# A change to a kernel

A Trainium2 kernel in Tile for eight cores. Each change is traced through the code before it is run; then its result is given, and at the end why.

## The inputs

From the reference program:

~~~python
kernel_name = 'mk_conv_preact_d1_conv_nchw128_9bf02f'
def setup_float32(seed: int = 0):
    np.random.seed(seed)
    _w = jnp.asarray
    def _rec_inputs():
        import jax
        import jax.numpy as jnp
        _gk = jax.random.key(0)
        x = -0.000296 + 1 * jax.random.normal(jax.random.fold_in(_gk, 1), (160, 128, 32, 32), jnp.float32)
        return x
    x = _rec_inputs()
    def _L0_conv_setup():
        import jax, jax.numpy as jnp
        import numpy as np
        N = 5
        IN_CH = 128
        OUT_CH = 128
        K = 3
        STRIDE = 1
        PAD = 1
        RES_DENOS = (3.0, 5.0)
        def _ste_floor(v):
            return v + jax.lax.stop_gradient(jnp.floor(v) - v)
        key = jax.random.key(0)
        kx, ku = jax.random.split(key)
        D = IN_CH * OUT_CH * K * K
        x = jax.random.normal(kx, (160, IN_CH, 32, 32), dtype=jnp.float32)
        U = jax.random.normal(ku, (N, D), dtype=jnp.float32) * jnp.sqrt(2.0 / D).astype(jnp.float32)
        return {'x': x, 'U': U}
    _L0_conv_all = _L0_conv_setup()
    _L0_conv_in = {k: v for k, v in _L0_conv_all.items() if k in ('U', )}
    del _L0_conv_all
    return {
        "x": x,
        "L0_conv_U": _L0_conv_in["U"],
    }
def setup_inputs():
    return {k: jnp.asarray(v).astype(jnp.bfloat16) for k, v in setup_float32(0).items()}
~~~

## The kernel

This version passes the check below.

~~~python
import concourse.bass as bass
import concourse.tile as tile
from concourse import mybir
from concourse.libnrt import get_dma_mask_from_physical, logical_to_physical_core_id, PhysicalAddress
from concourse.masks import make_identity
BF = mybir.dt.bfloat16
F32 = mybir.dt.float32
ET = mybir.EngineType
ALU = mybir.AluOpType
ACTF = mybir.ActivationFunctionType
AX = mybir.AxisListType
N_ARMS = 256
COUNTS = (4, 4, 5, 5, 5)
SLOTS = 3
MAGIC = 1.5 * 2.0**23
AHEAD = 6
def input_shard_spec():
    return {}
POS = [(s, p) for s in range(5) for p in range(COUNTS[s])]
FIRST = [sum(COUNTS[:s]) for s in range(5)]
N_POS = len(POS)
def image_of(rank, j):
    s, p = POS[j]
    shared = 7 * COUNTS[s]
    q = shared + p if rank == 0 else 7 * p + rank - 1
    if shared > 32:
        q = 7 * p + rank - (1 if p < 4 else 2)
        if rank == 0 or p == 4 and rank == 1:
            return None
    if q >= 32:
        return None
    return 5 * q + s
OWN = sum(image_of(0, j) is not None for j in range(N_POS))
MSGS = [(j, h, 2 * j + h) for j in range(4) for h in range(2)]
MSGS += [(j, None, (1, 2, 4, 6, 8, 9)[j % 6]) for j in range(4, N_POS)]
N_SEM = 10
GROUPS = (((1,), (2,), (4,), (5, 6), (3,), (7,)), ((1, 2), (4, 5, 6), (3, 7)))
N_ARRIVED = len(GROUPS[0]) + len(GROUPS[1]) * (N_SEM - 1)
def groups_of(m):
    return GROUPS[min(m, 1)]
def sem_of(r, m):
    (g,) = [i for i, rs in enumerate(groups_of(m)) if r in rs]
    if m == 0:
        return g
    return len(GROUPS[0]) + g * (N_SEM - 1) + MSGS[m][2] - 1
def kernel(tc, ins, outs):
    nc = tc.nc
    x_d = ins["x"].rearrange("b c h w -> c b (h w)")
    u_d = ins["L0_conv_U"].rearrange("n (o k) -> n o k", o=128)
    u_flat = ins["L0_conv_U"].rearrange("n k -> (n k)")
    out_d = outs[0].rearrange("b c h w -> c b (h w)")
    share = 5 * 128 * 1152 // 8
    with (
        tc.sbuf_pool(name="keep", bufs=1) as keep,
        tc.sbuf_pool(name="work", bufs=3) as work,
        tc.psum_pool(name="ps_t", bufs=3) as ps_t,
        tc.psum_pool(name="ps_c", bufs=4) as ps_c,
        tc.psum_pool(name="ps_s", bufs=1) as ps_s,
        tc.manual_schedule(engines={ET.PE, ET.Activation, ET.DVE, ET.SP, ET.Pool}),
    ):
        recv = keep.tile([128, 7, SLOTS * 2048], BF, name="recv")
        every = keep.tile([2, 8, 1], F32, name="every")
        xt = [keep.tile([128, 2048], BF, name=f"x_{i}") for i in range((N_POS + 1) // 2)]
        def part(t, j, h=None):
            at = 1024 * (j % 2)
            return t[:, at : at + 1024] if h is None else t[:, at + 512 * h : at + 512 * h + 512]
        def xs(j, h=None):
            return part(xt[j // 2], j, h)
        ut = [keep.tile([128, 1152], BF, name=f"u_{s}") for s in range(5)]
        wt = [keep.tile([128, 9, 128], BF, name=f"w_{s}") for s in range(5)]
        xp = [keep.tile([128, 34, 34], BF, name=f"xp_{i}") for i in range(4)]
        piece = keep.tile([128, share // 128], BF, name="piece")
        with tc.collective(
            replica_groups=[list(range(8))],
            shared_outs=[recv[:], every[:]],
            sems=N_ARRIVED + SLOTS + 1,
        ) as cc:
            arrived = lambda r, m: cc.sems[sem_of(r, m)]
            ack = cc.sems[N_ARRIVED : N_ARRIVED + SLOTS]
            every_sem = cc.sems[N_ARRIVED + SLOTS]
            def load(items, ranged=False, eng=nc.sync):
                for arm in tc.SwitchCoreId([eng.engine], n=N_ARMS):
                    r = arm.logical % 8
                    if ranged:
                        mine = u_flat[r * share : (r + 1) * share].rearrange("(p f) -> p f", p=128)
                        nc.sync.dma_start(out=piece[:], in_=mine)
                    for it in items:
                        if isinstance(it, tuple):
                            if r:
                                eng.dma_start(out=ut[it[1]][:], in_=u_d[it[1]])
                        elif image_of(r, it) is not None:
                            eng.dma_start(out=xs(it), in_=x_d[:, image_of(r, it), :])
            def target(it):
                return ut[it[1]][:] if isinstance(it, tuple) else xs(it)
            def gate(it):
                if it in scarce:
                    nc.vector.memset(target(it).bitcast(F32), 0.0)
                else:
                    nc.vector.memset(target(it)[:, :2], 0.0)
            load([0], ranged=True)
            nc.sync.dma_start(out=ut[0][:], in_=u_d[0])
            load([1])
            nc.sync.dma_start(out=ut[1][:], in_=u_d[1])
            warm = keep.tile([128, 512], BF, name="warm")
            nc.vector.memset(warm[:], 0.0)
            ones2 = keep.tile([2, 128], BF, name="ones2")
            nc.vector.memset(ones2[:], 1.0)
            half = keep.tile([128, 1], F32, name="half")
            nc.vector.memset(half[:], -0.5 + 2.0**-20)
            eps = keep.tile([128, 1], F32, name="eps")
            nc.vector.memset(eps[:], 1e-5)
            gmask = keep.tile([128, 128], F32, name="gmask")
            nc.vector.memset(gmask[:], 0.25)
            for t in xp:
                nc.vector.memset(t[:, 0:34:33, :], 0.0)
                nc.vector.memset(t[:, :, 0:34:33], 0.0)
            ident = keep.tile([128, 128], BF, name="ident")
            make_identity(nc, ident[:])
            ident15 = keep.tile([128, 128], BF, name="ident15")
            nc.vector.tensor_scalar(out=ident15[:], in0=ident[:], scalar1=15.0, scalar2=None, op0=ALU.mult)
            g3 = gmask[:].rearrange("p (g k) -> p g k", k=4)
            nc.gpsimd.affine_select(
                out=g3, in_=g3, pattern=[[-4, 32], [0, 4]], compare_op=ALU.is_ge,
                fill=0.0, base=0, channel_multiplier=1,
            )
            nc.gpsimd.affine_select(
                out=g3, in_=g3, pattern=[[4, 32], [0, 4]], compare_op=ALU.is_ge,
                fill=0.0, base=3, channel_multiplier=-1,
            )
            folds = [keep.tile([128, 360], BF, name=f"fold_{i}") for i in range(2)]
            part_mask = {}
            for n in (384, 512):
                part_mask[n] = keep.tile([128, 128], F32, name=f"gmask_{n}")
                nc.gpsimd.tensor_scalar(
                    out=part_mask[n][:], in0=gmask[:], scalar1=n / 1024, scalar2=0.0, op0=ALU.mult, op1=ALU.add
                )
            nc.gpsimd.memset(ut[2][:].bitcast(F32), 0.0)
            root = keep.tile([128, 1], F32, name="root")
            nc.scalar.activation(out=root[:], in_=eps[:], func=ACTF.Sqrt)
            def warm_up(n):
                for _ in range(n):
                    pd = ps_c.tile([128, 512], F32, name="ps")
                    nc.tensor.matmul(pd[:], lhsT=warm[:, :128], rhs=warm[:], start=True, stop=True)
            u3 = [u[:].rearrange("p (i t) -> p i t", t=9) for u in ut]
            turned, scaled = {}, {}
            def w_turn(s, c):
                pw = ps_t.tile([128, 3, 128], F32, name="pw")
                for t in range(3):
                    nc.tensor.matmul(pw[:, t, :], lhsT=u3[s][:, :, 3 * c + t], rhs=ident15[:], start=True, stop=True)
                turned[s, c] = pw
            def w_scale(s, a, b, on_dve=False):
                tf = work.tile([128, b - a, 128], F32, name="tf")
                src = turned[s, a // 3][:, a % 3 : a % 3 + b - a, :]
                if on_dve:
                    nc.vector.tensor_scalar(
                        out=tf[:], in0=src, scalar1=inv[:], scalar2=half[:], op0=ALU.mult, op1=ALU.add
                    )
                else:
                    nc.scalar.activation(out=tf[:], in_=src, func=ACTF.Identity, bias=half[:], scale=inv[:])
                scaled[s, a] = tf
            def w_round(s, a, b):
                first = max(k for t, k in scaled if t == s and k <= a)
                tf = scaled[s, first]
                nc.vector.tensor_scalar(
                    out=wt[s][:, a:b, :], in0=tf[:, a - first : b - first, :], scalar1=MAGIC, scalar2=-MAGIC, op0=ALU.add, op1=ALU.add
                )
            def bn(j, mv, i):
                st = work.tile([128, 2, 6], F32, name="st")
                for h in range(2):
                    nc.vector.bn_stats(out=st[:, h, :], in_=xs(j, h))
                nc.vector.bn_aggr(out=mv[:, i, :], in_=st[:])
                nc.vector.scalar_tensor_tensor(
                    out=mv[:, i, 1:2], in0=mv[:, i, 0:1], scalar=mv[:, i, 0:1], in1=mv[:, i, 1:2],
                    op0=ALU.mult, op1=ALU.add,
                )
            def spread(mv, n):
                pg = ps_s.tile([128, n, 2], F32, name="pt")
                nc.tensor.matmul(pg[:], lhsT=gmask[:], rhs=mv[:], start=True, stop=True)
                return pg
            junk = keep.tile([128, 1024], BF, name="junk")
            def sums(src, mv, i):
                n = src.shape[1]
                for k, func, scale in ((0, ACTF.Identity, 1.0 / 1024), (1, ACTF.Square, 1.0 / 32)):
                    nc.scalar.activation(
                        out=junk[:, :n], in_=src, func=func, scale=scale, accum_out=mv[:, i, k : k + 1]
                    )
            def group_mean(pg, n):
                gm = work.tile([128, n, 2], F32, name="gm")
                nc.vector.tensor_copy(out=gm[:], in_=pg[:])
                return gm
            def deviation(gm, n):
                var = work.tile([128, n], F32, name="var")
                for i in range(n):
                    nc.vector.scalar_tensor_tensor(
                        out=var[:, i : i + 1], in0=gm[:, i, 0:1], scalar=gm[:, i, 0:1], in1=gm[:, i, 1:2],
                        op0=ALU.mult, op1=ALU.subtract,
                    )
                nc.vector.tensor_scalar(
                    out=var[:], in0=var[:], scalar1=0.0, scalar2=-1.0, op0=ALU.min, op1=ALU.mult
                )
                std = work.tile([128, n], F32, name="std")
                nc.scalar.activation(out=std[:], in_=var[:], func=ACTF.Sqrt, bias=eps[:])
                return gm, std
            def scale_bias(gm, std, n):
                rstd = work.tile([128, n], F32, name="rstd")
                nc.vector.reciprocal(out=rstd[:], in_=std[:])
                nb = work.tile([128, n], F32, name="nb")
                nc.vector.scalar_tensor_tensor(
                    out=nb[:], in0=gm[:, :, 0], scalar=-1.0, in1=rstd[:], op0=ALU.mult, op1=ALU.mult
                )
                return [(rstd[:, i : i + 1], nb[:, i : i + 1]) for i in range(n)]
            def normalise(j, ab):
                nc.scalar.activation(
                    out=xp[j % len(xp)][:, 1:33, 1:33], in_=xs(j).rearrange("p (h w) -> p h w", w=32),
                    func=ACTF.Identity, bias=ab[1], scale=ab[0],
                )
            warm_up(8)
            mm = keep.tile([128, 2], BF, name="mm")
            for i, op in enumerate((ALU.max, ALU.min)):
                nc.vector.tensor_tensor(out=folds[i][:], in0=piece[:, :360], in1=piece[:, 360:], op=op)
            for i, op in enumerate((ALU.max, ALU.min)):
                nc.vector.tensor_reduce(out=mm[:, i : i + 1], in_=folds[i][:], axis=AX.X, op=op, negate=i == 1)
            nc.gpsimd.tensor_copy(out=xs(2)[:, :1], in_=mm[:, 1:2])
            def bn_part(j, src):
                st = keep.tile([128, 6], F32, name=f"st{j}")
                nc.vector.bn_stats(out=st[:], in_=src)
                return st
            st0 = bn_part(0, xs(0)[:, 640:])
            pt = ps_c.tile([2, 128], F32, name="ps")
            nc.tensor.matmul(pt[:], lhsT=mm[:], rhs=ident[:], start=True, stop=True)
            rm = keep.tile([2, 1], F32, name="rm")
            nc.vector.tensor_reduce(out=rm[:], in_=pt[:], axis=AX.X, op=ALU.max)
            cc.remote_dma_broadcast_einops(every[:], rm[:], remote_sem=every_sem, repeat="R p f -> S p R f")
            cc.wait_inc(every_sem, 16, acquire=[every[:]])
            scarce = [j for j in range(N_POS) if any(image_of(r, j) is None for r in range(8))] + [("u", 3), ("u", 4)]
            def clear(n):
                for _ in range(n):
                    nc.gpsimd.memset(target(scarce.pop(0)).bitcast(F32), 0.0)
            load(range(2, 6))
            load([6, 7], eng=nc.gpsimd)
            def bn_moments(st, j):
                mv = keep.tile([128, 1, 2], F32, name=f"mv{j}")
                nc.vector.bn_aggr(out=mv[:, 0, :], in_=st[:])
                nc.vector.scalar_tensor_tensor(
                    out=mv[:, 0, 1:2], in0=mv[:, 0, 0:1], scalar=mv[:, 0, 0:1], in1=mv[:, 0, 1:2],
                    op0=ALU.mult, op1=ALU.add,
                )
                return mv
            def spread_parts(act, dve, n):
                pg = ps_s.tile([128, 1, 2], F32, name="pt")
                nc.tensor.matmul(pg[:], lhsT=gmask[:], rhs=act[:], start=True, stop=False)
                nc.tensor.matmul(pg[:], lhsT=part_mask[n][:], rhs=dve[:], start=False, stop=True)
                return pg
            def square_up(src, mv, i, ks):
                n = src.shape[1]
                for k in ks:
                    nc.scalar.activation(
                        out=junk[:, :n], in_=src, func=(ACTF.Identity, ACTF.Square)[k], scale=(1.0 / 1024, 1.0 / 32)[k],
                        accum_out=mv[:, i, k : k + 1],
                    )
            act0 = keep.tile([128, 1, 2], F32, name="act0")
            act1 = keep.tile([128, 1, 2], F32, name="act1")
            def rows(j, a, b):
                return (
                    xp[j % len(xp)][:, 1 + a : 1 + b, 1:33],
                    xs(j)[:, 32 * a : 32 * b].rearrange("p (h w) -> p h w", w=32),
                )
            def act_rows(j, a, b, scale, bias):
                dst, src = rows(j, a, b)
                nc.scalar.activation(out=dst, in_=src, func=ACTF.Identity, bias=bias, scale=scale)
            square_up(xs(0)[:, :640], act0, 0, (0, 1))
            square_up(xs(1, 1), act1, 0, (0, 1))
            dve0 = bn_moments(st0, 0)
            st1 = bn_part(1, xs(1, 0))
            for c in range(2):
                w_turn(0, c)
            pg0 = spread_parts(act0, dve0, 384)
            w_turn(0, 2)
            warm_up(1)
            mean0 = keep.tile([128, 1], F32, name="mean0")
            nc.vector.tensor_copy(out=mean0[:], in_=pg0[:, 0, 0:1])
            top = keep.tile([2, 1], BF, name="top")
            nc.vector.tensor_reduce(out=top[:], in_=every[:].rearrange("p r f -> p (r f)"), axis=AX.X, op=ALU.max)
            pr = ps_c.tile([128, 1], F32, name="ps")
            nc.tensor.matmul(pr[:], lhsT=ones2[:], rhs=top[:], start=True, stop=True)
            warm_up(2)
            dve1 = keep.tile([128, 1, 2], F32, name="dve1")
            nc.vector.bn_aggr(out=dve1[:, 0, :], in_=st1[:])
            msq0 = keep.tile([128, 1], F32, name="msq0")
            nc.vector.scalar_tensor_tensor(
                out=msq0[:], in0=mean0[:], scalar=mean0[:], in1=eps[:], op0=ALU.mult, op1=ALU.subtract
            )
            nc.vector.scalar_tensor_tensor(
                out=dve1[:, 0, 1:2], in0=dve1[:, 0, 0:1], scalar=dve1[:, 0, 0:1], in1=dve1[:, 0, 1:2],
                op0=ALU.mult, op1=ALU.add,
            )
            var0 = keep.tile([128, 1], F32, name="var0")
            nc.vector.scalar_tensor_tensor(
                out=var0[:], in0=pg0[:, 0, 1:2], scalar=msq0[:], in1=eps[:], op0=ALU.subtract, op1=ALU.max
            )
            std0 = keep.tile([128, 1], F32, name="std0")
            nc.scalar.activation(out=std0[:], in_=var0[:], func=ACTF.Sqrt)
            inv = keep.tile([128, 1], F32, name="inv")
            nc.vector.reciprocal(out=inv[:], in_=pr[:])
            for c in range(3):
                w_scale(0, 3 * c, 3 * c + 3)
            pg1 = spread_parts(act1, dve1, 512)
            warm_up(3)
            rstd0 = keep.tile([128, 1], F32, name="rstd0")
            nc.vector.reciprocal(out=rstd0[:], in_=std0[:])
            def dve_rows(a, b):
                dst, src = rows(0, a, b)
                nc.vector.tensor_scalar(
                    out=dst, in0=src, scalar1=mean0[:], scalar2=rstd0[:], op0=ALU.subtract, op1=ALU.mult
                )
            dve_rows(0, 13)
            w_round(0, 0, 1)
            w_round(0, 1, 3)
            w_round(0, 3, 6)
            gm1 = group_mean(pg1, 1)
            nb0 = keep.tile([128, 1], F32, name="nb0")
            nc.vector.scalar_tensor_tensor(
                out=nb0[:], in0=mean0[:], scalar=-1.0, in1=rstd0[:], op0=ALU.mult, op1=ALU.mult
            )
            act_rows(0, 13, 32, rstd0[:], nb0[:])
            w_round(0, 6, 9)
            box = {1: deviation(gm1, 1)}
            s2 = keep.tile([128, 1], F32, name="s2")
            nc.vector.tensor_scalar(out=s2[:], in0=pr[:], scalar1=1.0 / 15.0, scalar2=None, op0=ALU.mult)
            clear(8)
            norm = {}
            before = [[] for _ in range(2 * N_POS)]
            amid = [[] for _ in range(2 * N_POS)]
            after = [[] for _ in range(2 * N_POS)]
            def at(where, k, f, *a, **kw):
                where[k].append(lambda: f(*a, **kw))
            def measure(js):
                mv = box[js[0]] = work.tile([128, len(js), 2], F32, name="mv")
                bn(js[0], mv, 0)
                if len(js) > 1:
                    sums(xs(js[1]), mv, 1)
            def finish(js):
                box[js[0]] = deviation(group_mean(spread(box[js[0]], len(js)), len(js)), len(js))
            def settle(js):
                for j, ab in zip(js, scale_bias(*box[js[0]], len(js))):
                    norm[j] = ab
            def norm_late(j):
                normalise(j, norm[j])
            def measure_act(j):
                box[j] = work.tile([128, 1, 2], F32, name="mv")
                sums(xs(j), box[j], 0)
            def settle_1():
                ((scale, bias),) = scale_bias(*box[1], 1)
                act_rows(1, 0, 17, scale, bias)
                act_rows(1, 17, 32, scale, bias)
            at(before, 1, settle_1)
            at(before, 1, measure, [2])
            at(before, 1, measure_act, 3)
            for j in (2, 3):
                at(amid, j, finish, [j])
                at(before, j + 1, settle, [j])
                at(before, j + 1, norm_late, j)
            for j in range(4, N_POS, 2):
                js = [i for i in (j, j + 1) if i < N_POS]
                at(before, 2 * j - 5, measure, js)
                at(amid, 2 * j - 3, finish, js)
                at(before, 2 * j - 2, settle, js)
                at(before, 2 * j - 2, norm_late, j)
                if len(js) > 1:
                    at(before, 2 * j - 1, norm_late, j + 1)
            for s in range(1, 5):
                for c in range(3):
                    k = 2 * FIRST[s] - 6 + c
                    at(before, k, w_turn, s, c)
                    at(before, k, w_scale, s, 3 * c, 3 * c + 3)
                    at(before, k + 1, w_round, s, 3 * c, 3 * c + 3)
            early, late = [("u", 2), 8, 9, 10, 11, 12], [13, ("u", 3), 14, 15, 16, 17, 18, ("u", 4), 19, 20, 21, 22]
            for i, it in enumerate(early):
                at(after, i, gate, it)
            at(before, 8, load, early)
            for i, it in enumerate(late):
                at(after, 5 + i, gate, it)
            at(before, 18, load, late)
            def parts_of(j, h):
                return [(0, 12), (12, 16)] if j == h == 0 else [(0, 16)]
            def sent(r, j, h):
                if h is None:
                    return [(0, 32)]
                return parts_of(j, h) if r == 1 else [(0, 16)]
            for j in range(N_POS):
                s, _ = POS[j]
                pad = xp[j % len(xp)]
                for h in range(2):
                    for f in before[2 * j + h]:
                        f()
                    for a, b in parts_of(j, h):
                        ps = ps_c.tile([128, 512], F32, name="ps")[:, : 32 * (b - a)]
                        for t in range(9):
                            if t == 5 and a == 0:
                                for f in amid[2 * j + h]:
                                    f()
                            dy, dx = divmod(t, 3)
                            nc.tensor.matmul(
                                ps.rearrange("p (h w) -> p h w", w=32), lhsT=wt[s][:, t, :],
                                rhs=pad[:, 16 * h + a + dy : 16 * h + b + dy, dx : dx + 32],
                                start=t == 0, stop=t == 8,
                            )
                        x = xs(j, h)[:, 32 * a : 32 * b]
                        nc.vector.scalar_tensor_tensor(
                            out=x, in0=ps, scalar=s2[:], in1=x, op0=ALU.mult, op1=ALU.add
                        )
                    for f in after[2 * j + h]:
                        f()
            def columns(j, h, base=0):
                at = base + 1024 * (j % 2)
                return slice(at, at + 1024) if h is None else slice(at + 512 * h, at + 512 * h + 512)
            def slot(j):
                return j // 2 % SLOTS * 2048
            def step(v):
                return v[1] - v[0] if len(v) > 1 else 1
            def bank(j):
                return j // 2
            for arm in tc.SwitchCoreId([ET.Pool, ET.SP], n=N_ARMS):
                me = arm.logical % 8
                chip = arm.logical - me
                phys = lambda rank: PhysicalAddress.from_phys(
                    logical_to_physical_core_id(chip + rank, arm.node_id_4), node_id=arm.node_id_4
                )
                if me:
                    to = phys(0)
                    mask = get_dma_mask_from_physical(arm.pa.phys, to.phys)
                    owned = SLOTS - 1
                    for m, (j, h, _) in enumerate(MSGS):
                        if image_of(me, j) is None:
                            continue
                        if bank(j) > owned:
                            owned = bank(j)
                            cc.wait_inc(ack[owned % SLOTS], 1, block_collective=True)
                        whole = columns(j, h)
                        for a, b in sent(me, j, h):
                            at = whole.start + 32 * a
                            cols = slice(at, at + 32 * (b - a))
                            cc.remote_dma(
                                recv[:, me - 1, slot(j) + cols.start : slot(j) + cols.stop], xt[j // 2][:, cols],
                                remote_sem=arrived(me, m), pid=to.pnc, routing_id=to.rid, dma_engine_mask=mask,
                            )
                else:
                    cc.wait_entry_barrier(synchronizes=[recv[:]])
                    for m, (j, h, _) in enumerate(MSGS):
                        rows = slice(0, 1024) if h is None else slice(512 * h, 512 * h + 512)
                        if image_of(0, j) is not None:
                            nc.sync.dma_start(out=out_d[:, image_of(0, j), rows], in_=xs(j, h))
                        for g in groups_of(m):
                            rs = [r for r in g if image_of(r, j) is not None]
                            if rs:
                                cols = columns(j, h, slot(j))
                                mine = recv[:, rs[0] - 1 : rs[-1] : step(rs), cols]
                                count = sum(
                                    get_dma_mask_from_physical(phys(r).phys, arm.pa.phys).bit_count()
                                    * len(sent(r, j, h))
                                    for r in rs
                                )
                                cc.wait_inc(
                                    arrived(rs[0], m), count, acquire=[recv[:, r - 1, cols] for r in rs]
                                )
                                bs = [image_of(r, j) for r in rs]
                                nc.sync.dma_start(
                                    out=out_d[:, bs[0] : bs[-1] + 1 : step(bs), rows], in_=mine
                                )
                            if j % 2 == 0 or h == 0:
                                continue
                            for r in g:
                                if all(image_of(r, i) is None for i in range(N_POS) if bank(i) == bank(j) + SLOTS):
                                    continue
                                back = get_dma_mask_from_physical(arm.pa.phys, phys(r).phys)
                                at = slot(j)
                                cc.remote_sem_update(
                                    ack[bank(j) % SLOTS], pid=phys(r).pnc, routing_id=phys(r).rid,
                                    dma_engine_mask=back & -back, release=[recv[:, r - 1, at : at + 2048]],
                                )
~~~

## The check

Each version is built for the chip and then run in the instruction-level simulator with its race detector on. The run must end, and the outputs must be finite and agree with the reference within bounds. A version can fail by a data race, a semaphore race, a deadlock, NaN or inf, wrong values, a read of memory that it has not written, or a refusal by the build. The simulator fills memory that was never written with NaN and refuses most reads of bytes that still belong to an earlier tile. Tile gives a tile its slot at its first write; tiles of one tag take their slots in the order in which the code first writes them, while other ready work may be reordered; a deadlock over slots is found when the kernel is built. The race detector takes semaphore waits and drains, with what follows from them, as order. Queue order serves between TensorE's matmuls and transposes, except in the row-tile case below; on another engine it does not order a compute instruction's write after an earlier compute instruction's read, whatever the distance. It also counts as data races, when nothing orders them, two engines on one PSUM bank and 32-partition quadrant, reads included; two matmuls from different row tiles of one tiling mode into one bank and quadrant; and two Pool instructions in which different Q7 cores both read or both write the same 16 partitions, the cores being counted from each operand's start partition. A wait on an engine's compute instruction covers its earlier compute instructions. Most reads of SBUF or PSUM bytes last written under another tensor's name are refused, padding included.

## Change 1, to the kernel above

~~~diff
--- before.py
+++ after.py
@@ -78,9 +78,11 @@
             arrived = lambda r, m: cc.sems[sem_of(r, m)]
             ack = cc.sems[N_ARRIVED : N_ARRIVED + SLOTS]
             every_sem = cc.sems[N_ARRIVED + SLOTS]
-            def load(items, ranged=False, eng=nc.sync):
+            def load(items, ranged=False, eng=nc.sync, ranks=range(8)):
                 for arm in tc.SwitchCoreId([eng.engine], n=N_ARMS):
                     r = arm.logical % 8
+                    if r not in ranks:
+                        continue
                     if ranged:
                         mine = u_flat[r * share : (r + 1) * share].rearrange("(p f) -> p f", p=128)
                         nc.sync.dma_start(out=piece[:], in_=mine)
@@ -88,7 +90,7 @@
                         if isinstance(it, tuple):
                             if r:
                                 eng.dma_start(out=ut[it[1]][:], in_=u_d[it[1]])
-                        elif image_of(r, it) is not None:
+                        elif image_of(r, it) is not None and (r or it < 6 or eng is nc.gpsimd):
                             eng.dma_start(out=xs(it), in_=x_d[:, image_of(r, it), :])
             def target(it):
                 return ut[it[1]][:] if isinstance(it, tuple) else xs(it)
@@ -127,13 +129,10 @@
                 out=g3, in_=g3, pattern=[[4, 32], [0, 4]], compare_op=ALU.is_ge,
                 fill=0.0, base=3, channel_multiplier=-1,
             )
-            folds = [keep.tile([128, 360], BF, name=f"fold_{i}") for i in range(2)]
-            part_mask = {}
-            for n in (384, 512):
-                part_mask[n] = keep.tile([128, 128], F32, name=f"gmask_{n}")
-                nc.gpsimd.tensor_scalar(
-                    out=part_mask[n][:], in0=gmask[:], scalar1=n / 1024, scalar2=0.0, op0=ALU.mult, op1=ALU.add
-                )
+            gmean = keep.tile([128, 128], BF, name="gmean")
+            nc.gpsimd.tensor_scalar(
+                out=gmean[:], in0=gmask[:], scalar1=1.0 / 1024, scalar2=0.0, op0=ALU.mult, op1=ALU.add
+            )
             nc.gpsimd.memset(ut[2][:].bitcast(F32), 0.0)
             root = keep.tile([128, 1], F32, name="root")
             nc.scalar.activation(out=root[:], in_=eps[:], func=ACTF.Sqrt)
@@ -149,7 +148,8 @@
                     nc.tensor.matmul(pw[:, t, :], lhsT=u3[s][:, :, 3 * c + t], rhs=ident15[:], start=True, stop=True)
                 turned[s, c] = pw
             def w_scale(s, a, b, on_dve=False):
-                tf = work.tile([128, b - a, 128], F32, name="tf")
+                pool, name = (work, "tf") if s else (keep, f"tf0_{a}")
+                tf = pool.tile([128, b - a, 128], F32, name=name)
                 src = turned[s, a // 3][:, a % 3 : a % 3 + b - a, :]
                 if on_dve:
                     nc.vector.tensor_scalar(
@@ -214,20 +214,60 @@
                     out=xp[j % len(xp)][:, 1:33, 1:33], in_=xs(j).rearrange("p (h w) -> p h w", w=32),
                     func=ACTF.Identity, bias=ab[1], scale=ab[0],
                 )
-            warm_up(8)
+            warm_up(6)
             mm = keep.tile([128, 2], BF, name="mm")
+            folds = [[keep.tile([128, n], BF, name=f"fold_{i}_{n}") for n in (360, 180)] for i in range(2)]
             for i, op in enumerate((ALU.max, ALU.min)):
-                nc.vector.tensor_tensor(out=folds[i][:], in0=piece[:, :360], in1=piece[:, 360:], op=op)
+                nc.vector.tensor_tensor(out=folds[i][0][:], in0=piece[:, :360], in1=piece[:, 360:], op=op)
             for i, op in enumerate((ALU.max, ALU.min)):
-                nc.vector.tensor_reduce(out=mm[:, i : i + 1], in_=folds[i][:], axis=AX.X, op=op, negate=i == 1)
+                wide, narrow = folds[i]
+                nc.vector.tensor_tensor(out=narrow[:], in0=wide[:, :180], in1=wide[:, 180:], op=op)
+            for i, op in enumerate((ALU.max, ALU.min)):
+                nc.vector.tensor_reduce(out=mm[:, i : i + 1], in_=folds[i][1][:], axis=AX.X, op=op, negate=i == 1)
             nc.gpsimd.tensor_copy(out=xs(2)[:, :1], in_=mm[:, 1:2])
-            def bn_part(j, src):
-                st = keep.tile([128, 6], F32, name=f"st{j}")
-                nc.vector.bn_stats(out=st[:], in_=src)
-                return st
-            st0 = bn_part(0, xs(0)[:, 640:])
+            def fold(pm, j, ks):
+                for k in ks:
+                    nc.tensor.matmul(
+                        pm[:], lhsT=gmean[:], rhs=xs(j)[:, 128 * k : 128 * k + 128], start=k == 0, stop=k == 7
+                    )
+            def squares(src, name):
+                e2 = keep.tile([128, 1], F32, name=name)
+                n = src.shape[1]
+                nc.scalar.activation(out=junk[:, :n], in_=src, func=ACTF.Square, scale=1.0 / 32, accum_out=e2[:])
+                return e2
+            def spread_to(pg, e2s):
+                for i, e2 in enumerate(e2s):
+                    nc.tensor.matmul(pg[:], lhsT=gmask[:], rhs=e2[:], start=i == 0, stop=i == len(e2s) - 1)
+            def column(name):
+                return keep.tile([128, 1], F32, name=name)
+            def mean_of(pm, name):
+                mean, msq = column(name), column(name + "_sq")
+                nc.vector.tensor_reduce(out=mean[:], in_=pm[:], axis=AX.X, op=ALU.add)
+                nc.vector.scalar_tensor_tensor(
+                    out=msq[:], in0=mean[:], scalar=mean[:], in1=eps[:], op0=ALU.mult, op1=ALU.subtract
+                )
+                return mean, msq
+            def std_of(pg, msq, name):
+                var, std = column(name + "_var"), column(name)
+                nc.vector.scalar_tensor_tensor(
+                    out=var[:], in0=pg[:], scalar=msq[:], in1=eps[:], op0=ALU.subtract, op1=ALU.max
+                )
+                nc.scalar.activation(out=std[:], in_=var[:], func=ACTF.Sqrt)
+                return std
+            def rows(j, a, b):
+                return (
+                    xp[j % len(xp)][:, 1 + a : 1 + b, 1:33],
+                    xs(j)[:, 32 * a : 32 * b].rearrange("p (h w) -> p h w", w=32),
+                )
+            def act_rows(j, a, b, scale, bias):
+                dst, src = rows(j, a, b)
+                nc.scalar.activation(out=dst, in_=src, func=ACTF.Identity, bias=bias, scale=scale)
+            e0 = squares(xs(0), "e0")
+            pm0 = ps_c.tile([128, 128], F32, name="ps")
+            fold(pm0, 0, range(5))
             pt = ps_c.tile([2, 128], F32, name="ps")
             nc.tensor.matmul(pt[:], lhsT=mm[:], rhs=ident[:], start=True, stop=True)
+            fold(pm0, 0, range(5, 8))
             rm = keep.tile([2, 1], F32, name="rm")
             nc.vector.tensor_reduce(out=rm[:], in_=pt[:], axis=AX.X, op=ALU.max)
             cc.remote_dma_broadcast_einops(every[:], rm[:], remote_sem=every_sem, repeat="R p f -> S p R f")
@@ -236,78 +276,30 @@
             def clear(n):
                 for _ in range(n):
                     nc.gpsimd.memset(target(scarce.pop(0)).bitcast(F32), 0.0)
-            load(range(2, 6))
-            load([6, 7], eng=nc.gpsimd)
-            def bn_moments(st, j):
-                mv = keep.tile([128, 1, 2], F32, name=f"mv{j}")
-                nc.vector.bn_aggr(out=mv[:, 0, :], in_=st[:])
-                nc.vector.scalar_tensor_tensor(
-                    out=mv[:, 0, 1:2], in0=mv[:, 0, 0:1], scalar=mv[:, 0, 0:1], in1=mv[:, 0, 1:2],
-                    op0=ALU.mult, op1=ALU.add,
-                )
-                return mv
-            def spread_parts(act, dve, n):
-                pg = ps_s.tile([128, 1, 2], F32, name="pt")
-                nc.tensor.matmul(pg[:], lhsT=gmask[:], rhs=act[:], start=True, stop=False)
-                nc.tensor.matmul(pg[:], lhsT=part_mask[n][:], rhs=dve[:], start=False, stop=True)
-                return pg
-            def square_up(src, mv, i, ks):
-                n = src.shape[1]
-                for k in ks:
-                    nc.scalar.activation(
-                        out=junk[:, :n], in_=src, func=(ACTF.Identity, ACTF.Square)[k], scale=(1.0 / 1024, 1.0 / 32)[k],
-                        accum_out=mv[:, i, k : k + 1],
-                    )
-            act0 = keep.tile([128, 1, 2], F32, name="act0")
-            act1 = keep.tile([128, 1, 2], F32, name="act1")
-            def rows(j, a, b):
-                return (
-                    xp[j % len(xp)][:, 1 + a : 1 + b, 1:33],
-                    xs(j)[:, 32 * a : 32 * b].rearrange("p (h w) -> p h w", w=32),
-                )
-            def act_rows(j, a, b, scale, bias):
-                dst, src = rows(j, a, b)
-                nc.scalar.activation(out=dst, in_=src, func=ACTF.Identity, bias=bias, scale=scale)
-            square_up(xs(0)[:, :640], act0, 0, (0, 1))
-            square_up(xs(1, 1), act1, 0, (0, 1))
-            dve0 = bn_moments(st0, 0)
-            st1 = bn_part(1, xs(1, 0))
-            for c in range(2):
-                w_turn(0, c)
-            pg0 = spread_parts(act0, dve0, 384)
+            load(range(2, 4))
+            load([4, 5], eng=nc.gpsimd)
+            load([6, 7], eng=nc.gpsimd, ranks=[0])
+            w_turn(0, 0)
+            pg0 = ps_s.tile([128, 1], F32, name="pt")
+            spread_to(pg0, [e0])
+            mean0, msq0 = mean_of(pm0, "mean0")
+            std0 = std_of(pg0, msq0, "std0")
+            w_turn(0, 1)
             w_turn(0, 2)
-            warm_up(1)
-            mean0 = keep.tile([128, 1], F32, name="mean0")
-            nc.vector.tensor_copy(out=mean0[:], in_=pg0[:, 0, 0:1])
+            pm1 = ps_c.tile([128, 128], F32, name="ps")
+            fold(pm1, 1, range(8))
+            e1 = [squares(xs(1, 0), "e1_0")]
             top = keep.tile([2, 1], BF, name="top")
             nc.vector.tensor_reduce(out=top[:], in_=every[:].rearrange("p r f -> p (r f)"), axis=AX.X, op=ALU.max)
             pr = ps_c.tile([128, 1], F32, name="ps")
             nc.tensor.matmul(pr[:], lhsT=ones2[:], rhs=top[:], start=True, stop=True)
             warm_up(2)
-            dve1 = keep.tile([128, 1, 2], F32, name="dve1")
-            nc.vector.bn_aggr(out=dve1[:, 0, :], in_=st1[:])
-            msq0 = keep.tile([128, 1], F32, name="msq0")
-            nc.vector.scalar_tensor_tensor(
-                out=msq0[:], in0=mean0[:], scalar=mean0[:], in1=eps[:], op0=ALU.mult, op1=ALU.subtract
-            )
-            nc.vector.scalar_tensor_tensor(
-                out=dve1[:, 0, 1:2], in0=dve1[:, 0, 0:1], scalar=dve1[:, 0, 0:1], in1=dve1[:, 0, 1:2],
-                op0=ALU.mult, op1=ALU.add,
-            )
-            var0 = keep.tile([128, 1], F32, name="var0")
-            nc.vector.scalar_tensor_tensor(
-                out=var0[:], in0=pg0[:, 0, 1:2], scalar=msq0[:], in1=eps[:], op0=ALU.subtract, op1=ALU.max
-            )
-            std0 = keep.tile([128, 1], F32, name="std0")
-            nc.scalar.activation(out=std0[:], in_=var0[:], func=ACTF.Sqrt)
-            inv = keep.tile([128, 1], F32, name="inv")
+            rstd0 = column("rstd0")
+            nc.vector.reciprocal(out=rstd0[:], in_=std0[:])
+            inv = column("inv")
             nc.vector.reciprocal(out=inv[:], in_=pr[:])
-            for c in range(3):
-                w_scale(0, 3 * c, 3 * c + 3)
-            pg1 = spread_parts(act1, dve1, 512)
-            warm_up(3)
-            rstd0 = keep.tile([128, 1], F32, name="rstd0")
-            nc.vector.reciprocal(out=rstd0[:], in_=std0[:])
+            for a, b in ((0, 1), (1, 3), (3, 6), (6, 7)):
+                w_scale(0, a, b)
             def dve_rows(a, b):
                 dst, src = rows(0, a, b)
                 nc.vector.tensor_scalar(
@@ -315,19 +307,22 @@
                 )
             dve_rows(0, 13)
             w_round(0, 0, 1)
+            w_scale(0, 7, 9, on_dve=True)
             w_round(0, 1, 3)
-            w_round(0, 3, 6)
-            gm1 = group_mean(pg1, 1)
-            nb0 = keep.tile([128, 1], F32, name="nb0")
+            w_round(0, 7, 9)
+            nb0 = column("nb0")
             nc.vector.scalar_tensor_tensor(
                 out=nb0[:], in0=mean0[:], scalar=-1.0, in1=rstd0[:], op0=ALU.mult, op1=ALU.mult
             )
+            w_round(0, 3, 6)
+            w_round(0, 6, 7)
             act_rows(0, 13, 32, rstd0[:], nb0[:])
-            w_round(0, 6, 9)
-            box = {1: deviation(gm1, 1)}
-            s2 = keep.tile([128, 1], F32, name="s2")
+            e1.append(squares(xs(1, 1), "e1_1"))
+            mean1, msq1 = mean_of(pm1, "mean1")
+            s2 = column("s2")
             nc.vector.tensor_scalar(out=s2[:], in0=pr[:], scalar1=1.0 / 15.0, scalar2=None, op0=ALU.mult)
-            clear(8)
+            clear(4)
+            box = {}
             norm = {}
             before = [[] for _ in range(2 * N_POS)]
             amid = [[] for _ in range(2 * N_POS)]
@@ -350,9 +345,16 @@
                 box[j] = work.tile([128, 1, 2], F32, name="mv")
                 sums(xs(j), box[j], 0)
             def settle_1():
-                ((scale, bias),) = scale_bias(*box[1], 1)
-                act_rows(1, 0, 17, scale, bias)
-                act_rows(1, 17, 32, scale, bias)
+                pg1 = ps_s.tile([128, 1], F32, name="pt")
+                spread_to(pg1, e1)
+                std1 = std_of(pg1, msq1, "std1")
+                rstd1, nb1 = column("rstd1"), column("nb1")
+                nc.vector.reciprocal(out=rstd1[:], in_=std1[:])
+                nc.vector.scalar_tensor_tensor(
+                    out=nb1[:], in0=mean1[:], scalar=-1.0, in1=rstd1[:], op0=ALU.mult, op1=ALU.mult
+                )
+                act_rows(1, 0, 17, rstd1[:], nb1[:])
+                act_rows(1, 17, 32, rstd1[:], nb1[:])
             at(before, 1, settle_1)
             at(before, 1, measure, [2])
             at(before, 1, measure_act, 3)
@@ -374,10 +376,11 @@
                     at(before, k, w_turn, s, c)
                     at(before, k, w_scale, s, 3 * c, 3 * c + 3)
                     at(before, k + 1, w_round, s, 3 * c, 3 * c + 3)
-            early, late = [("u", 2), 8, 9, 10, 11, 12], [13, ("u", 3), 14, 15, 16, 17, 18, ("u", 4), 19, 20, 21, 22]
+            early, late = [("u", 2), 6, 7, 8, 9, 10, 11, 12], [13, ("u", 3), 14, 15, 16, 17, 18, ("u", 4), 19, 20, 21, 22]
             for i, it in enumerate(early):
-                at(after, i, gate, it)
-            at(before, 8, load, early)
+                if it not in (6, 7):
+                    at(after, max(i - 2, 0), gate, it)
+            at(before, 6, load, early)
             for i, it in enumerate(late):
                 at(after, 5 + i, gate, it)
             at(before, 18, load, late)
@@ -395,15 +398,16 @@
                         f()
                     for a, b in parts_of(j, h):
                         ps = ps_c.tile([128, 512], F32, name="ps")[:, : 32 * (b - a)]
-                        for t in range(9):
-                            if t == 5 and a == 0:
+                        taps = (0, 1, 2, 7, 8, 3, 4, 5, 6) if j == h == 0 else range(9)
+                        for i, t in enumerate(taps):
+                            if i == 5 and a == 0:
                                 for f in amid[2 * j + h]:
                                     f()
                             dy, dx = divmod(t, 3)
                             nc.tensor.matmul(
                                 ps.rearrange("p (h w) -> p h w", w=32), lhsT=wt[s][:, t, :],
                                 rhs=pad[:, 16 * h + a + dy : 16 * h + b + dy, dx : dx + 32],
-                                start=t == 0, stop=t == 8,
+                                start=i == 0, stop=i == 8,
                             )
                         x = xs(j, h)[:, 32 * a : 32 * b]
                         nc.vector.scalar_tensor_tensor(
~~~

### Trace

1. The hunks in order.
 - `load` gains `ranks`, skipping other ranks with `continue`; rank 0 loads an image only if `it < 6` or the engine is Pool.
 - `folds` (one level) and `part_mask` go; bf16 `gmean` = gmask/1024 comes, written by Pool.
 - `w_scale` for s=0 takes keep tiles `tf0_{a}`.
 - warm_up 8→6; two-level folds; new `fold`, `squares`, `spread_to`, `mean_of`, `std_of`; `pm0` in ps_c tag "ps" and `pg0` in ps_s tag "pt".
 - Image statistics of 0 and 1 move to PE sums and ACT squares; `pm1` comes; loads split into 2–3 on SP, 4–5 on Pool, 6–7 on Pool for rank 0.
 - Weight scaling split (0,1),(1,3),(3,6),(6,7), and (7,9) on DVE; `clear(4)`.
 - `settle_1` computes image 1's deviation.
 - `early` gains 6 and 7, ungated; load moves from 8 to 6.
 - Taps reordered for j=h=0.

2. Does the new condition drop an image that rank 0 owns? For s=2,3,4, COUNTS is 5 and shared=35>32, so `if rank == 0 ...: return None`. Rank 0 owns only j=0..7. Images 0–3 come on SP and 4, 5 on Pool (`it < 6`), and 6, 7 through `eng=nc.gpsimd, ranks=[0]`. Other ranks have `r` true and get 6 and 7 from `load(early)`. Every owned image is loaded exactly once.

3. Are loads placed before reads? `measure` for js=[6,7] sits at `before[2*6-5=7]`; `load(early)` is at before 6. `measure` of [8,9] is at 11, and `w_turn(2,0)` at 2*8-6=10. Images 4, 5 are measured at 3, loaded earlier. These precede their reads.

4. Do never-loaded tiles still hold zeros? scarce is 8..22, then u3, u4. `clear(4)` pops 8..11. Gate positions are u2 at 0, 8 at 1, 9 at 2, 10 at 3, 11 at 4, 12 at 5, all ahead of before 6. Image 12 now remains in scarce, so `gate(12)` clears its whole 1024 columns. Late gates run at 5 to 16, before 18; 13, 14, 15 now also take the full memset. u2 on rank 0 keeps Pool's early memset. No scarce tile is left unwritten.

5. Ungated 6 and 7: the SP load of ranks 1–7 follows a Pool load that only rank 0 performs. Could rank 0's read lose its link to the Pool DMA, the later writer being in an arm it does not take? The printed code has nearly the same dependence shape at xs(9): a Pool memset, a DVE memset of two columns, an SP load that rank 0's arm omits, then an ACT read. Tile tracks the accesses itself, and the empty arm also already occurs: rank 0 issues nothing for late. Here the first writer is a DMA, whose completion carries its own semaphore. No printed line removes that dependency, but the arm handling itself is unprinted, so some doubt stays.

6. PSUM space: ps_t 3 banks (1536 B per tile), ps_c 4, ps_s 1, giving 8. "ps" tiles in order: six warm tiles in slots 0,1,2,3,0,1; pm0 slot 2; pt 3; pm1 0; pr 1; two warm tiles 2 and 3, in either order; first conv parts likely the warm tiles' slots again, which nobody reads. Warm slot 2 needs `mean_of(pm0)` on DVE; warm slot 3 needs rm. A later conv part that takes slot 0 needs `mean_of(pm1)`, one that takes slot 1 needs s2; both precede the convolution in the DVE stream and need nothing from it. No slot cycle.

7. Could the engine chains close a cycle? PE: fold pm0, pt (needs mm), fold, w_turn, pg0 (needs e0), w_turn, pm1, pr (needs top). DVE: rm, mean0, msq0, var0, top, rstd0 (needs ACT std0), inv (needs pr), dve_rows. ACT: e0, std0, e1_0, four w_scale (need inv), act_rows, e1_1. pr needs top, which waits for the broadcast but not for ACT's scales. `settle_1` runs after j=0,h=0: spread waits on e1_1, then DVE, ACT, DVE. All edges point forward.

8. Accumulation: pm0's k=0 has start, k=7 stop. The pt matmul lies between k=4 and k=5, with its own start. The Trainium skill's PSUM page says first_mm clears bits only in its own 2 KiB bank and written quadrants; pm0 is slot 2, pt slot 3. The partial sum survives. `spread_to(pg1)` uses start on 0 and stop on 1.

9. Bank sharing: `w_scale(0, 6, 7)` is on ACT and `w_scale(0, 7, 9, on_dve=True)` on DVE, both reading turned[0,2]. Can they overlap? That PSUM page counts reads against reads as collisions. Tile serializes same-bank accesses of two engines within a tensor, so DVE waits for ACT. ACT's scale needs only inv, issued before on DVE; no deadlock. Closed.

10. Arithmetic: gmean is 2^-12, exact in bf16; group matmul plus the column sum over eight chunks gives the sum over 4×1024 values divided by 4096. Square scale 1/32 gives x²/1024, and gmask 0.25 averages four channels. msq=mean²−eps, var=max(E2−mean²+eps, eps). For image 1 the two 512-column halves add up. nb1=−mean·rstd. These match the normalisation.

11. Indices: (7,9) gives 7//3=2, 7%3=1, columns 1:3; (1,3) gives tile 0 columns 1:3; (6,7) tile 2 column 0. `first` in w_round picks 0, 1, 7, 3, 6 for the five calls: at w_round(0,0,1) only k=0 qualifies. wt[0] is filled 0..8. Taps (0,1,2,7,8,3,4,5,6) hold all nine; start at i=0, stop at i=8.

12. Legality: Pool touches only SBUF in gmean. The new stt operations have one PSUM input (pg) with SBUF scalars; the reduce of pm reads fp32 PSUM and writes fp32. bf16 max/min folds do not accumulate. junk is declared before squares; eps, half, inv are written before use. `e1` gets its second entry before settle_1 is called. The name `rows` is rebound only after every act_rows call has run.

13. Growth in keep is roughly 4608 B for tf0, plus 720 B of second folds, minus the part masks; the named tiles sum to about 185 KB, well under the roughly 208 KiB usable.

14. Nothing found reaches a failure. The riskiest new access is the ACT and DVE pair on turned[0,2], which Tile's same-bank ordering closes; next comes the two-path load of images 6 and 7, where `(r or it < 6 or eng is nc.gpsimd)` and `ranks=[0]` give each rank exactly one load. The forecast is a pass, the residual risk lying in dependencies across arms.

Verdict before the run: it passes the check (chance of passing: 83 in 100).

### Result

The version passed the check.

## Why change 1 passed

A near version deadlocked:

~~~text
concourse.bass_interp.DeadlockException: Deadlock detected!
Tile tf_2135 (needed by I-2136, InstTensorScalarPtr from kernel.py::154) is waiting for a slot of tag 'tf' (without tag= or offset=, a tile's tag is its name) of pool 'work' (bufs=3); all of that tag's slots are held by tf_2127, tf_2129, tf_2131.
If the tiles on a line above must be live at the same time, raise bufs= for their tag or give some of them another tag.
Core 0, ins I-2137, InstTensorScalarPtr from kernel.py::163 deadlocked waiting for instruction I-2136, InstTensorScalarPtr from kernel.py::154 to start in instruction I-2137
[cut]
~~~

From that version to this one:

~~~diff
--- before.py
+++ after.py
@@ -149,5 +149,6 @@
                 turned[s, c] = pw
             def w_scale(s, a, b, on_dve=False):
-                tf = work.tile([128, b - a, 128], F32, name="tf")
+                pool, name = (work, "tf") if s else (keep, f"tf0_{a}")
+                tf = pool.tile([128, b - a, 128], F32, name=name)
                 src = turned[s, a // 3][:, a % 3 : a % 3 + b - a, :]
                 if on_dve:
@@ -380,5 +381,5 @@
                 if it not in (6, 7):
                     at(after, max(i - 2, 0), gate, it)
-            at(before, 8, load, early)
+            at(before, 6, load, early)
             for i, it in enumerate(late):
                 at(after, 5 + i, gate, it)
~~~

The place that could most easily have broken is the slots of the scaled weights for s=0. There are five `w_scale` calls before the convolution: a = 0, 1, 3, 6 on ACT, and a = 7 on DVE. The DVE call stands between `w_round(0, 0, 1)` and `w_round(0, 1, 3)`.

In the near version all five tiles came from `work`, tag 'tf', bufs=3. After `w_round(0, 0, 1)` frees the first tile, a = 1, 3 and 6 hold the three slots, likely the message's tf_2127, tf_2129 and tf_2131. The DVE scale I-2136 then needs tf_2135. The tile to be freed next is a = 1, and its reader, likely I-2137, is queued on DVE behind I-2136. The message reports that wait: I-2137, from the `nc.vector.tensor_scalar` line of `w_round`, waits for I-2136 to start. The build found this, so no program existed.

Here `pool, name = (work, "tf") if s else (keep, f"tf0_{a}")` gives each of the five its own tag in `keep`, so none of the five waits for a slot; the scales of s = 1 to 4 still share the three 'tf' slots. The rule that tiles of one tag share `bufs` slots is Tile's, and the message confirms it. The other differing line, `at(before, 6, load, early)`, names no 'tf' tile.

On a chip. No chip run of this version is shown, and a pass in the simulator leaves that open.

The trace in hindsight. The forecast was right, but step 14 puts the risk elsewhere: "riskiest new access is the ACT and DVE pair on turned[0,2]". The near run shows it was the 'tf' slots: five tiles on three. Step 6 counted slots in PSUM only. Steps 1 and 13 noted the `keep` tiles without saying what they prevent. Step 7's cycle check left slots out, though its conclusion holds here.

Step 9, "needs only inv": the ACT scale also reads `turned[0, 2]` and `half`, both produced earlier, so the close stands. Step 12, "The new stt operations have one PSUM input (pg)": only the one in `std_of` has; those for `msq` and `nb1` have none.

The pass settles the doubt in step 5 about the two-path load of images 6 and 7.

To carry over. When a change splits a producer into more tiles of one tag, or moves one producer onto the engine that also runs the consumers, count the live tiles against bufs and check that the freeing reader is not queued behind the producer on that engine.
